# A change to a kernel

A Trainium2 kernel in raw Bass. Each change is traced through the code before it is run; then its result is given, and at the end why.

## The inputs

From the reference program:

~~~python
kernel_name = 'mk_adj_resnorm_d2_adj_r2_6af5ce'
_drawn_inputs = setup_inputs
def setup_inputs(seed: int=0):
    np.random.seed(seed)
    _w = jnp.asarray
    def _rec_inputs():
        import jax
        import jax.numpy as jnp
        _gk = jax.random.key(seed)
        x = -0.000929 + 1 * jax.random.normal(jax.random.fold_in(_gk, 1), (8, 2048, 64), jnp.float32)
        _a = jax.random.bernoulli(jax.random.fold_in(_gk, 2), 0.00390625, (8, 2048, 2048))
        _a = jnp.logical_or(_a, jnp.swapaxes(_a, -1, -2))
        _a = jnp.logical_or(_a, jnp.eye(2048, dtype=bool))
        _af = _a.astype(jnp.float32)
        _af = _af * jax.random.uniform(jax.random.fold_in(_gk, 3), (8, 2048, 2048), jnp.float32, 0.05, 1)
        adj = _af
        return (x, adj)
    x, adj = _rec_inputs()
    def _L0_gnn_setup():
        import jax, jax.numpy as jnp
        import numpy as np
        B, N, C, R = (4, 2048, 64, 16)
        EPS = 1e-12
        key = jax.random.key(seed)
        k_x, k_w, k_u = jax.random.split(key, 3)
        x = jax.random.normal(k_x, (B, N, C), dtype=jnp.float32)
        W = jax.random.uniform(k_w, (B, N, N), dtype=jnp.float32)
        U = 0.01 * jax.random.normal(k_u, (N, R), dtype=jnp.float32)
        w_scale = jnp.asarray(1.0, dtype=jnp.float32)
        return {'x': x, 'W': W, 'U': U, 'w_scale': w_scale}
    _L0_gnn_all = _L0_gnn_setup()
    _L0_gnn_in = {k: v for k, v in _L0_gnn_all.items() if k in ('U', 'w_scale')}
    del _L0_gnn_all
    def _L1_gnn_setup():
        import jax, jax.numpy as jnp
        import numpy as np
        B, N, F_IN, F_OUT = (128, 256, 64, 64)
        key = jax.random.key(seed)
        k1, k2, k3, k4 = jax.random.split(key, 4)
        stdv = 1.0 / np.sqrt(F_OUT)
        inp = jax.random.normal(k1, (B, N, F_IN), dtype=jnp.float32)
        adj = jax.random.uniform(k2, (B, N, N), dtype=jnp.float32)
        weight = jax.random.uniform(k3, (F_IN, F_OUT), minval=-stdv, maxval=stdv, dtype=jnp.float32)
        bias = jax.random.uniform(k4, (F_OUT,), minval=-stdv, maxval=stdv, dtype=jnp.float32)
        return {'input': inp, 'adj': adj, 'weight': weight, 'bias': bias}
    _L1_gnn_all = _L1_gnn_setup()
    _L1_gnn_in = {k: v for k, v in _L1_gnn_all.items() if k in ('weight', 'bias')}
    del _L1_gnn_all
    return {'x': x, 'adj': adj, 'L0_gnn_U': _L0_gnn_in['U'], 'L0_gnn_w_scale': _L0_gnn_in['w_scale'], 'L1_gnn_weight': _L1_gnn_in['weight'], 'L1_gnn_bias': _L1_gnn_in['bias']}
def setup_inputs(seed=0):
    import zlib
    import numpy as np
    out = dict(_drawn_inputs(seed))
    spreads = {}
    factors = {'L0_gnn_U': 64.0}
    for name, (base, spread) in spreads.items():
        noise = np.random.default_rng([zlib.crc32(name.encode()), seed]).standard_normal(out[name].shape)
        drawn = base * np.exp(spread * noise) if base else spread * noise
        out[name] = jnp.asarray(drawn.astype(out[name].dtype))
    for name, factor in factors.items():
        out[name] = (out[name] * factor).astype(out[name].dtype)
    return out
~~~

## The kernel

This version passes the check below.

~~~python
from contextlib import ExitStack
import concourse.bass as bass
from concourse import mybir
F32 = mybir.dt.float32
BF16 = mybir.dt.bfloat16
I32 = mybir.dt.int32
ALU = mybir.AluOpType
ACT = mybir.ActivationFunctionType
AX_X = mybir.AxisListType.X
P = 128
CHUNK = 4
CW = CHUNK * P
DEG_EPS = 1e-12
LN_EPS = 1e-5
LEFT_PARTS = (0, 0, 0, 1, 1, 1, 2, 2)
RIGHT_PARTS = (0, 1, 2, 0, 1, 2, 0, 1)
EARLY = 6
LEAD = 10
SPREAD = (6, 7, 4, 5, 0, 8, 9, 10, 11, 12, 13, 14, 15, 1, 2, 3)
BEHIND = (3, 2, 2, 2, 2, 2, 2, 1, 2, 1, 1, 1)
BY_ONES = 2
SPAN = 2 * CHUNK
FIRST = 4
CLEAR_AT = 1
KT = 6
Z_ORDER = (2, 0, 3, 1)
ROOT_GUESS = 0x5F3759DF
ROOT_ROUNDS = 3
ROOT_STEPS = 2 + 3 * ROOT_ROUNDS
DEG_STEPS = 3 + ROOT_STEPS
N0_STEPS = 8 + ROOT_STEPS
Y_READ = 1
N1_STEPS = 7 + ROOT_STEPS
def build_chunks(T):
    return [(j, g, list(range(CHUNK * g, min(CHUNK * g + CHUNK, j + 1)))) for j in range(T) for g in range(j // CHUNK + 1)]
def diagonal(i):
    return ("diagonal", i, list(range(i + 1, CHUNK * (i // CHUNK) + CHUNK)))
def above(g, i):
    return ("above", i, list(range(CHUNK * g, CHUNK * g + CHUNK)))
def mix_plan():
    def diagonals(i):
        return ("turn", [[diagonal(i), diagonal(i + 2)], [diagonal(i + 1), diagonal(i + 5)],
                         [diagonal(i + 4), diagonal(i + 6)]])
    def turn(*units):
        return ("turn", [[above(g, i)] for g, i in units])
    return [diagonals(0), ("spread_out",), turn((2, 0), (3, 0), (2, 1)),
            ("rows", 0, [8, 9, 10]),
            ("weight",), turn((3, 1), (2, 2), (3, 2)), ("turn_out",),
            ("rows", 0, [11, 12, 4]),
            turn((2, 3), (3, 3), (2, 4)),
            ("rows", 1, [0, 1]), ("rows", 0, [13]),
            turn((3, 4), (2, 5), (3, 5)), ("chunk", 0),
            ("rows", 1, [2, 3]),
            turn((2, 6), (3, 6), (2, 7)), ("chunk", 1),
            ("rows", 1, [4]), ("rows", 0, [14, 15]),
            turn((3, 7), (1, 0), (1, 1)), ("free", range(8, 16), 0, 8), ("chunk", 2),
            ("rows", 1, [5, 6, 7]),
            turn((1, 2), (1, 3), (3, 8)), ("chunk", 3),
            ("rows", 0, [0, 1, 5, 6, 7, 2, 3]), ("leave", 0),
            ("free", [4, 5, 6, 7], 0, 8), ("free", [0, 1, 2, 3], 0, 4),
            diagonals(8), ("turn_y",), ("norm", 0),
            ("rows", 1, [15, 8, 12]),
            turn((3, 9), (3, 10), (3, 11)),
            ("rows", 1, [13, 14]), ("free", [12, 13, 14, 15], 8, 16),
            ("rows", 1, [9, 10, 11]), ("leave", 1), ("norm", 1)]
def window_loads():
    return [("free", [8, 9, 10, 11], 8, 12)]
def chunk_groups(first, alone, chunks):
    return [list(range(first, first + alone))][:alone] + [list(range(c, c + 3)) for c in range(first + alone, len(chunks) - 2, 3)]
def window_plan(T, chunks):
    n = LEAD
    groups = chunk_groups(FIRST, 0, chunks)
    plan = [("piece", 0), ("piece", 1), ("turn", 0)] + [("piece", k) for k in range(2, n)]
    for group, behind in zip(groups, BEHIND):
        plan += [("chunk", c) for c in group] + [("gate", c) for c in group]
        for _ in range(behind):
            plan.append(("piece", n))
            n += 1
    return plan, n
def graph_layers(nc, x, adj, u, w_scale, weight, bias, out):
    B, N, C = x.shape
    R = u.shape[1]
    T = N // P
    G = T // CHUNK
    chunks = build_chunks(T)
    NCH = len(chunks)
    plan_of_mix = mix_plan()
    entries = [entry for step in plan_of_mix if step[0] == "turn" for entry in step[1]]
    units = [unit for entry in entries for unit in entry]
    fulls = [unit for unit in units if unit[0] == "above"]
    NE, NU, NF = len(entries), len(units), len(fulls)
    done_by = [sum(len(entry) for entry in entries[:e + 1]) for e in range(NE)]
    unit_at = {(unit[1], unit[2][0] // CHUNK): n for n, unit in enumerate(units)}
    slots = [(step[1], i) for step in plan_of_mix if step[0] == "rows" for i in step[2]]
    wanted = [(i, 2 * phase + half) for phase, i in slots for half in range(2)]
    tile_at = {u: n for n, u in enumerate(u for u in wanted if u in [(f[1], f[2][0] // CHUNK) for f in fulls])}
    NS = len([1 for phase, i in slots if (i, 2 * phase) not in tile_at or (i, 2 * phase + 1) not in tile_at]) - 2
    loads_behind = window_loads()
    reloads = [sum(step[0] == "free" and row in step[1] for step in plan_of_mix + loads_behind) for row in range(T)]
    PHASES = G // 2
    HALF = T // PHASES
    spread_order = list(SPREAD)
    freed = [n for n, m in enumerate(spread_order) if m >= EARLY]
    pieces = [(m, h) for m in spread_order for h in range(G // 2)]
    NP = len(pieces)
    ONES_FROM = T - BY_ONES
    spans = [(j, lo, min(lo + SPAN, j)) for j in range(1, ONES_FROM) for lo in range(0, j, SPAN)]
    SUMMED = len(spans)
    first_of_row = {}
    for c, (j, _, _) in enumerate(chunks):
        first_of_row.setdefault(j, c)
    adj_rows = adj.rearrange("b (r p) n -> b r p n", p=P)
    x_tiles = x.rearrange("b (t p) c -> b p t c", p=P)
    out_tiles = out.rearrange("b (t p) c -> b p t c", p=P)
    def place(row, par):
        return row if row >= EARLY or par == 0 else T + row
    def loads(row, b, t, n):
        again = reloads[row]
        return 16 * ((1 + again) * (b if row >= EARLY else t) + (1 if n == 1 else 1 + again))
    with ExitStack() as ctx:
        def sb(name, shape, dt=F32):
            return ctx.enter_context(nc.sbuf_tensor(name, shape, dt))
        def pb(name, shape, dt=F32):
            return ctx.enter_context(nc.psum_tensor(name, shape, dt))
        def sem(name):
            return ctx.enter_context(nc.semaphore(name))
        rows = sb("rows", [P, T + EARLY, N])
        xs = sb("xs", [P, 2, T, C])
        shared = sb("shared", [P, N])
        z = shared[:, 0:T * C].rearrange("p (t c) -> p t c", c=C)
        u_left = sb("u_left", [P, N], BF16)
        u_right = sb("u_right", [P, N], BF16)
        kt_more = sb("kt_more", [P, KT - 2, CW])
        kt = [shared[:, T * C:T * C + CW], shared[:, T * C + CW:T * C + 2 * CW]] + [kt_more[:, k, :] for k in range(KT - 2)]
        ut = sb("ut", [P, G // 2, CW])
        yt = ut
        sums = sb("sums", [P, CW])
        square = sb("square", [P, T, C])
        part = square[:, HALF:2 * HALF]
        ident = sb("ident", [P, P])
        ident_b = sb("ident_b", [P, P], BF16)
        ones = sb("ones", [P, 32])
        weight2 = sb("weight2", [P, P])
        bias_b = sb("bias_b", [P, 1, C])
        scale_b = sb("scale_b", [P, 1])
        row_sums = sb("row_sums", [P, T, G])
        row_sum = sb("row_sum", [P, T])
        deg = sb("deg", [P, T])
        deg_fix = sb("deg_fix", [P, T])
        d = sb("d", [P, T])
        d_out = sb("d_out", [P, T])
        n0_mean = sb("n0_mean", [P, HALF])
        n0_var = sb("n0_var", [P, HALF])
        n0_fix = sb("n0_fix", [P, HALF])
        n0_inv = sb("n0_inv", [P, HALF])
        n1_mean = sb("n1_mean", [P, T])
        n1_var = sb("n1_var", [P, T])
        n1_fix = sb("n1_fix", [P, T])
        n1_inv = sb("n1_inv", [P, T])
        zero = sb("zero", [P, 1])
        ps_a = pb("ps_a", [P, 2, CW])
        ps_t = pb("ps_t", [P, 2, CW])
        ps_o = pb("ps_o", [P, 2, CW])
        ps_c = pb("ps_c", [P, CW])
        ps_v = pb("ps_v", [P, CW])
        u_in = rows[:, T + 2, 0:T * R].rearrange("p (t r) -> p t r", r=R)
        u_rest = rows[:, T + 2, 512:512 + T * R].rearrange("p (t r) -> p t r", r=R)
        u_rest2 = rows[:, T + 2, 1024:1024 + T * R].rearrange("p (t r) -> p t r", r=R)
        u_part = rows[:, T + 2, 1536:1536 + 3 * T * R // 2].bitcast(BF16).rearrange("p (s t r) -> p s t r", s=3, r=R)
        u_stack = rows[:, T + 3, :].bitcast(BF16).rearrange("p (e t s r) -> p e t s r", e=2, t=T, r=R)
        adj_in = [sem(f"adj_in{r}") for r in range(T + EARLY)]
        x_in = [sem("x_in0"), sem("x_in1")]
        u_in_done = sem("u_in_done")
        const_in = sem("const_in")
        ident_0 = sem("ident_0")
        ident_1 = sem("ident_1")
        weight_zero = sem("weight_zero")
        const_set = sem("const_set")
        u_split = sem("u_split")
        left_stacked = sem("left_stacked")
        u_turned = sem("u_turned")
        u_ready = sem("u_ready")
        gate_ready = sem("gate_ready")
        gate_done = sem("gate_done")
        flip_ready = sem("flip_ready")
        sum_done = sem("sum_done")
        acc_step = sem("acc_step")
        sums_zero = sem("sums_zero")
        k_done = sem("k_done")
        col_ready = sem("col_ready")
        col_out = sem("col_out")
        col_turned = sem("col_turned")
        deg_step = sem("deg_step")
        z_ready = sem("z_ready")
        scale_done = sem("scale_done")
        kt_ready = sem("kt_ready")
        kt_done = sem("kt_done")
        kt_used = sem("kt_used")
        slot_done = sem("slot_done")
        y_ready = sem("y_ready")
        y_out = sem("y_out")
        y_turned = sem("y_turned")
        n0_step = sem("n0_step")
        x1_ready = sem("x1_ready")
        row_used = sem("row_used")
        u_out = sem("u_out")
        half_spread = sem("half_spread")
        o_ready = sem("o_ready")
        o_out = sem("o_out")
        f_ready = sem("f_ready")
        n1_step = sem("n1_step")
        n1_read = sem("n1_read")
        out_ready = sem("out_ready")
        stored = sem("stored")
        def by_node(a):
            return a.rearrange("q (p t) -> q p t", t=T)
        turn_banks = [ps_t[:, 0, :], ps_t[:, 1, :], ps_c[:, :], ps_o[:, 0, :]]
        gate_banks = [ps_a[:, 0, :], ps_a[:, 1, :], ps_v[:, :], ps_o[:, 1, :]]
        def since(b, c):
            return c if b == 0 else c - FIRST
        def bank(b, c):
            return since(b, c) % 3 if since(b, c) >= 0 else 3
        def by_tile(ps):
            return ps[:, :, :].rearrange("p b n -> p (b n)").bitcast(BF16).rearrange("q (t p) -> q p t", t=T)
        block = ctx.enter_context(nc.Block())
        @block.sync
        def _(sp):
            def load_row(b, t, par, row):
                sp.dma_start(rows[:, place(row, par), :], adj_rows[b, row]).then_inc(adj_in[place(row, par)], 16)
            def store(b, par):
                sp.wait_ge(out_ready, b + 1)
                sp.dma_start(out_tiles[b], xs[:, par]).then_inc(stored, 16)
            def behind_the_mix(b, t, par, spread_before=True, last=False):
                if not last:
                    if spread_before:
                        sp.wait_ge(row_used, T * b)
                    else:
                        sp.wait_ge(u_ready, 2)
                    for row in range(EARLY):
                        load_row(b + 1, t + par, 1 - par, row)
                if spread_before:
                    store(b - 1, 1 - par)
                turned, read, ended = 0, 0, 0
                for step in plan_of_mix:
                    if step[0] == "turn":
                        turned += len(step[1])
                    elif step[0] == "rows":
                        read += sum((i, 2 * step[1]) not in tile_at or (i, 2 * step[1] + 1) not in tile_at for i in step[2])
                    elif step[0] == "leave":
                        read, ended = read - 1, ended + 1
                    elif step[0] == "free":
                        sp.wait_ge(kt_ready, NE * b + turned)
                        sp.wait_ge(slot_done, NS * b + read)
                        if ended == 1:
                            sp.wait_ge(y_ready, PHASES * b + ended)
                        for row in step[1]:
                            load_again(b, par, row, step[2], step[3])
                sp.wait_ge(y_ready, PHASES * b + PHASES)
                for step in loads_behind:
                    if step[0] == "free":
                        for row in step[1]:
                            load_again(b, par, row, step[2], step[3])
                    elif not last:
                        load_next(b, t, par, step[1])
            def load_again(b, par, row, lo, hi):
                sp.dma_start(rows[:, place(row, par), lo * P:hi * P], adj_rows[b, row][:, lo * P:hi * P]).then_inc(
                    adj_in[place(row, par)], 16)
            def load_next(b, t, par, n):
                sp.wait_ge(row_used, T * b + freed[n] + 1)
                load_row(b + 1, t + par, 1 - par, spread_order[freed[n]])
            def behind_the_spread(b, t, par, spread_before=True):
                for n in range(sum(step[0] == "next" for step in loads_behind), T - EARLY):
                    load_next(b, t, par, n)
                if spread_before:
                    sp.wait_ge(stored, 16 * b)
                sp.dma_start(xs[:, 1 - par], x_tiles[b + 1]).then_inc(x_in[1 - par], 16)
            sp.dma_start(u_in, u.rearrange("(p t) r -> p t r", p=P)).then_inc(u_in_done, 16)
            for row in range(T):
                load_row(0, 0, 0, row)
            sp.dma_start(xs[:, 0], x_tiles[0]).then_inc(x_in[0], 16)
            behind_the_mix(0, 0, 0, spread_before=False)
            behind_the_spread(0, 0, 0, spread_before=False)
            for t in range(B // 2 - 1):
                behind_the_mix(2 * t + 1, t, 1)
                behind_the_spread(2 * t + 1, t, 1)
                behind_the_mix(2 * t + 2, t + 1, 0)
                behind_the_spread(2 * t + 2, t + 1, 0)
            behind_the_mix(B - 1, B // 2 - 1, 1, last=True)
            for h in range(G // 2):
                tiles = slice(h * T // 2, (h + 1) * T // 2)
                sp.wait_ge(out_ready, B + h)
                sp.dma_start(out_tiles[B - 1][:, tiles], xs[:, 0, tiles]).then_inc(stored, 16)
            sp.wait_ge(stored, 16 * (B + 1))
        @block.gpsimd
        def _(pool):
            pool.memset(ident[:, :], 0.0).then_inc(ident_0, 1)
            pool.wait_ge(ident_0, 1)
            pool.affine_select(out=ident[:, :], in_=ident[:, :], compare_op=ALU.not_equal, fill=1.0, base=0,
                               pattern=[[-1, P]], channel_multiplier=1).then_inc(ident_1, 1)
            def column_sums(b, par):
                base = SUMMED * b
                pool.wait_ge(sums_zero, b + 1)
                for n, (j, lo, hi) in enumerate(spans):
                    pool.wait_ge(k_done, NCH * b + first_of_row[j] + (hi - 1) // CHUNK + 1)
                    if n:
                        pool.wait_ge(acc_step, base + n)
                    acc = shared[:, lo * P:hi * P]
                    pool.tensor_tensor(acc, acc, rows[:, place(j, par), lo * P:hi * P], ALU.add).then_inc(acc_step, 1)
            column_sums(0, 0)
            column_sums(1, 1)
            for t in range(B // 2 - 1):
                column_sums(2 * t + 2, 0)
                column_sums(2 * t + 3, 1)
        @block.tensor
        def _(pe):
            def build_chunk(b, t, par, c):
                j, g, blocks = chunks[c]
                w = P * len(blocks)
                into = turn_banks[bank(b, c)]
                if first_of_row[j] == c:
                    pe.wait_ge(adj_in[place(j, par)], loads(j, b, t, 1))
                if since(b, c) >= 3:
                    pe.wait_ge(sum_done, NCH * b + c - 2)
                elif since(b, c) < 0 and c > 0:
                    pe.wait_ge(sum_done, NCH * b + c)
                elif since(b, c) < 0 and b > 1:
                    pe.wait_ge(n1_read, 2 * (b - 1))
                for k, i in enumerate(blocks):
                    last = pe.transpose(into[:, k * P:(k + 1) * P],
                                        rows[:, place(i, par), j * P:(j + 1) * P], ident[:, :])
                last.then_inc(flip_ready, 1)
            def gate_chunk(b, c):
                j, g, blocks = chunks[c]
                w = P * len(blocks)
                if since(b, c) >= 3:
                    pe.wait_ge(k_done, NCH * b + c - 2)
                elif since(b, c) < 0:
                    if c > 0:
                        pe.wait_ge(k_done, NCH * b + c)
                elif b > 0:
                    if since(b, c) < 2:
                        pe.wait_ge(y_out, PHASES * b)
                    else:
                        pe.wait_ge(n0_step, N0_STEPS * (PHASES * b - 1) + Y_READ)
                pe.matmul(gate_banks[bank(b, c)][:, 0:w], u_left[:, j * P:(j + 1) * P], u_right[:, g * CW:g * CW + w],
                          start=True, stop=True).then_inc(gate_ready, 1)
            def column_sums(b, par, j):
                if j == ONES_FROM:
                    pe.wait_ge(acc_step, SUMMED * (b + 1))
                    pe.wait_ge(sum_done, NCH * (b + 1))
                    for g in range(G):
                        pe.matmul(ps_c[32 * g:32 * g + 32, :], ones[:, :], shared[:, g * CW:(g + 1) * CW],
                                  start=True, stop=False, skip_group_check=True)
                for g in range(G):
                    w = min(CW, (j - CHUNK * g) * P)
                    pe.wait_ge(k_done, NCH * b + first_of_row[j] + g + 1)
                    last = pe.matmul(ps_c[32 * g:32 * g + 32, 0:w], ones[:, :],
                                     rows[:, place(j, par), g * CW:g * CW + w],
                                     start=False, stop=(j == T - 1), skip_group_check=True)
                if j == T - 1:
                    last.then_inc(col_ready, 1)
            def turn_sums(b):
                pe.wait_ge(col_out, b + 1)
                pe.wait_ge(k_done, NCH * (b + 1))
                if b > 0:
                    pe.wait_ge(n0_step, N0_STEPS * PHASES * b)
                for k in range(CHUNK):
                    last = pe.transpose(ps_v[:, k * P:(k + 1) * P], sums[:, k * P:(k + 1) * P], ident[:, :])
                last.then_inc(col_turned, 1)
            def turn_k(b, par, e):
                if e < 2:
                    pe.wait_ge(k_done, NCH * b + NCH)
                elif e == 2:
                    pe.wait_ge(col_out, b + 1)
                else:
                    pe.wait_ge(kt_done, NU * b + done_by[e - 3])
                lane = 0
                for _, i, cols in entries[e]:
                    for j in cols:
                        last = pe.transpose(turn_banks[e % 3][:, lane * P:(lane + 1) * P],
                                            rows[:, place(j, par), i * P:(i + 1) * P], ident[:, :])
                        lane += 1
                last.then_inc(kt_ready, 1)
            def product(b, par, phase, i, first, last):
                if phase == 0 or first:
                    pe.wait_ge(z_ready, G * b + G if phase else G * b + Z_ORDER.index(i // CHUNK) + 1)
                halves = sorted(range(2), key=lambda half: (i, 2 * phase + half) not in tile_at)
                for half in halves:
                    g = 2 * phase + half
                    if (i, g) in unit_at:
                        pe.wait_ge(kt_done, NU * b + unit_at[i, g] + 1)
                    if (i, g) in tile_at:
                        moving = kt[tile_at[i, g] % KT][:, :]
                    else:
                        moving = rows[:, place(i, par), g * CW:(g + 1) * CW]
                    product = pe.matmul(ps_a[C * half:C * half + C, phase, :], z[:, i], moving,
                                        start=first, stop=True, skip_group_check=True)
                    if (i, g) in tile_at:
                        product.then_inc(kt_used, 1)
                    elif last and half == halves[-1]:
                        product.then_inc(y_ready, 1)
                    elif half == halves[-1]:
                        product.then_inc(slot_done, 1)
            def mix_batch(b, par, spread_before):
                e, did = len(plan_of_mix[0][1]), [0] * PHASES
                for step in plan_of_mix[1:]:
                    if step[0] == "turn":
                        for _ in step[1]:
                            turn_k(b, par, e)
                            e += 1
                    elif step[0] == "rows":
                        phase = step[1]
                        for i in step[2]:
                            did[phase] += 1
                            product(b, par, phase, i, did[phase] == 1, did[phase] == T)
                    elif step[0] == "turn_y":
                        turn_y(b, 0)
                    elif step[0] == "chunk" and b < B - 1:
                        build_chunk(b + 1, (b + 1) // 2, 1 - par, step[1])
                        gate_chunk(b + 1, step[1])
                    elif step[0] in ("weight", "turn_out") and spread_before:
                        for h in range(G // 2):
                            (times_weight if step[0] == "weight" else turn_out)(b - 1, h)
            def turn_y(b, phase):
                pe.wait_ge(y_out, PHASES * b + phase + 1)
                if phase == 0:
                    pe.wait_ge(scale_done, b + 1)
                else:
                    pe.wait_ge(n0_step, N0_STEPS * (PHASES * b + phase - 1) + Y_READ)
                for k in range(CHUNK):
                    last = pe.transpose(ps_v[:, k * P:(k + 1) * P], yt[:, phase, k * P:(k + 1) * P], ident[:, :])
                last.then_inc(y_turned, 1)
            def piece(b, t, par, n):
                m, h = pieces[n]
                final = T - 1 if b == B - 1 else spread_order[-1]
                if n == 0 and b < B - 1:
                    pe.wait_ge(k_done, NCH * (b + 1) + FIRST)
                elif n == 0:
                    pe.wait_ge(n1_read, 2 * b)
                if h == 0 or b == B - 1:
                    pe.wait_ge(x1_ready, PHASES * b + m // HALF + 1)
                    pe.wait_ge(adj_in[place(m, par)], loads(m, b, t, 2))
                for q in range(2):
                    g = 2 * h + q
                    last = pe.matmul(ps_o[C * q:C * q + C, h, :], xs[:, par, m, :],
                                     rows[:, place(m, par), g * CW:(g + 1) * CW],
                                     start=(m == spread_order[0]), stop=(m == final), skip_group_check=True)
                if b == B - 1 and m == final:
                    last.then_inc(half_spread, 1)
                elif h == G // 2 - 1:
                    last.then_inc(row_used, 1)
            def times_weight(b, h):
                pe.wait_ge(u_out, 2 * b + h + 1)
                pe.wait_ge(const_in, 64)
                pe.matmul(ps_o[:, h, :], weight2[:, :], ut[:, h, :], start=True, stop=True,
                          skip_group_check=True).then_inc(o_ready, 1)
            def turn_out(b, h):
                pe.wait_ge(o_out, 2 * b + h + 1)
                for k in range(CHUNK):
                    last = pe.transpose(ps_o[:, h, k * P:(k + 1) * P], ut[:, h, k * P:(k + 1) * P], ident[:, :])
                last.then_inc(f_ready, 1)
            plan, planned = window_plan(T, chunks)
            def window(b, t, par):
                for what, n in plan:
                    if what == "piece":
                        piece(b, t, par, n)
                    elif what == "turn":
                        turn_y(b, PHASES - 1)
                    elif what == "chunk":
                        build_chunk(b + 1, t + par, 1 - par, n)
                    else:
                        gate_chunk(b + 1, n)
                close_build(b + 1, 1 - par)
                for n in range(planned, NP):
                    piece(b, t, par, n)
            def close_build(b, par):
                for j in range(ONES_FROM, T):
                    column_sums(b, par, j)
                turn_k(b, par, 0)
                turn_k(b, par, 1)
                turn_sums(b)
                turn_k(b, par, 2)
            pe.wait_ge(const_set, 4)
            pe.wait_ge(left_stacked, 3)
            for e, ps in enumerate((ps_a, ps_t)):
                target = ps[:, :, :].rearrange("p b n -> p (b n)").bitcast(BF16)
                if e == 1:
                    pe.wait_ge(u_split, 5 + 3)
                for tt in range(T):
                    last = pe.transpose(target[:, tt * P:(tt + 1) * P],
                                        u_stack[:, e, tt].rearrange("p s r -> p (s r)"), ident_b[:, :])
                last.then_inc(u_turned, 1)
            pe.wait_ge(u_ready, 2)
            pe.wait_ge(ident_1, 1)
            for c in range(0, NCH, 2):
                for k in (c, c + 1):
                    build_chunk(0, 0, 0, k)
                for k in (c, c + 1):
                    gate_chunk(0, k)
            close_build(0, 0)
            for b in range(B - 1):
                mix_batch(b, b % 2, b > 0)
                window(b, b // 2, b % 2)
            mix_batch(B - 1, 1, True)
            early = [n for n, (m, _) in enumerate(pieces) if m < HALF]
            late = [n for n, (m, _) in enumerate(pieces) if m >= HALF]
            order = [[n for n in some if pieces[n][1] == h] for some in (early, late) for h in range(G // 2)]
            for part, some in enumerate(order):
                for k, n in enumerate(some):
                    piece(B - 1, B // 2 - 1, 1, n)
                    if part == 0 and k == 1:
                        turn_y(B - 1, PHASES - 1)
                    if part == 3 and k == 1:
                        times_weight(B - 1, 0)
                    if part == 3 and k == 3:
                        turn_out(B - 1, 0)
            times_weight(B - 1, 1)
            turn_out(B - 1, 1)
        @block.scalar
        def _(act):
            def gate(b, c):
                w = P * len(chunks[c][2])
                act.wait_ge(gate_ready, NCH * b + c + 1)
                act.activation(gate_banks[bank(b, c)][:, 0:w], gate_banks[bank(b, c)][:, 0:w],
                               ACT.Sigmoid).then_inc(gate_done, 1)
            def degrees(b):
                act.wait_ge(col_ready, b + 1)
                act.copy(sums[:, :], ps_c[:, :]).then_inc(col_out, 1)
            def spread_out(b):
                act.wait_ge(row_used, T * b + T)
                for h in range(G // 2):
                    act.copy(ut[:, h, :], ps_o[:, h, :]).then_inc(u_out, 1)
            def leave_out(b, h):
                act.wait_ge(o_ready, 2 * b + h + 1)
                act.copy(ut[:, h, :], ps_o[:, h, :]).then_inc(o_out, 1)
            def mix_batch(b, spread_before):
                def turn(e):
                    act.wait_ge(kt_ready, NE * b + e + 1)
                    lane = 0
                    for kind, i, cols in entries[e]:
                        w = len(cols) * P
                        if kind == "above":
                            f = tile_at[i, cols[0] // CHUNK]
                            if f >= KT:
                                act.wait_ge(kt_used, NF * b + f - KT + 1)
                            to = kt[f % KT][:, :]
                        else:
                            to = rows[:, place(i, b % 2), cols[0] * P:(cols[-1] + 1) * P]
                        act.copy(to, turn_banks[e % 3][:, lane:lane + w]).then_inc(kt_done, 1)
                        lane += w
                def leave(phase):
                    act.wait_ge(y_ready, PHASES * b + phase + 1)
                    act.copy(yt[:, phase, :], ps_a[:, phase, :]).then_inc(y_out, 1)
                e = 0
                for step in plan_of_mix:
                    if step[0] == "turn":
                        for _ in step[1]:
                            turn(e)
                            e += 1
                    elif step[0] == "spread_out" and spread_before:
                        spread_out(b - 1)
                    elif step[0] == "weight" and spread_before:
                        for h in range(G // 2):
                            leave_out(b - 1, h)
                    elif step[0] == "chunk" and b < B - 1:
                        gate(b + 1, step[1])
                    elif step[0] == "leave":
                        leave(step[1])
            def clear_sums():
                act.copy(shared[:, :], zero[:, :].to_broadcast([P, N])).then_inc(sums_zero, 1)
            def build(b):
                for c in range(FIRST if b else 0, NCH):
                    gate(b, c)
                    if b and since(b, c) == CLEAR_AT:
                        clear_sums()
                degrees(b)
            act.wait_ge(weight_zero, 1)
            for q in range(2):
                half = slice(C * q, C * q + C)
                act.dma_start(weight2[half, half], weight).then_inc(const_in, 16)
            act.dma_start(bias_b[:, 0, :], bias.partition_broadcast(P)).then_inc(const_in, 16)
            act.dma_start(scale_b[:, :], w_scale.partition_broadcast(P)).then_inc(const_in, 16)
            act.wait_ge(u_split, 5)
            for part in range(3):
                slots = [s for s in range(len(LEFT_PARTS)) if LEFT_PARTS[s] == part]
                act.copy(u_stack[:, 0, :, slots[0]:slots[-1] + 1, :],
                         u_part[:, part].unsqueeze(2).to_broadcast([P, T, len(slots), R])).then_inc(left_stacked, 1)
            act.wait_ge(u_turned, 1)
            act.copy(by_node(u_left[:, :]), by_tile(ps_a)).then_inc(u_ready, 1)
            act.wait_ge(const_set, 4)
            clear_sums()
            build(0)
            mix_batch(0, False)
            build(1)
            for t in range(B // 2 - 1):
                mix_batch(2 * t + 1, True)
                build(2 * t + 2)
                mix_batch(2 * t + 2, True)
                build(2 * t + 3)
            mix_batch(B - 1, True)
            for h in range(G // 2):
                act.wait_ge(half_spread, h + 1)
                act.copy(ut[:, h, :], ps_o[:, h, :]).then_inc(u_out, 1)
                leave_out(B - 1, h)
        @block.vector
        def _(dve):
            def inverse_root(link, inv, v, fix):
                bits = inv.bitcast(I32)
                link(dve.tensor_scalar(bits, v.bitcast(I32), 1, None, ALU.logical_shift_right))
                link(dve.tensor_scalar(bits, bits, -1, ROOT_GUESS, ALU.mult, ALU.add))
                for _ in range(ROOT_ROUNDS):
                    link(dve.scalar_tensor_tensor(fix, v, -0.5, inv, ALU.mult, ALU.mult))
                    link(dve.tensor_tensor(fix, fix, inv, ALU.mult))
                    link(dve.scalar_tensor_tensor(inv, fix, 1.5, inv, ALU.add, ALU.mult))
            def add(b, par, c):
                j, g, blocks = chunks[c]
                w = P * len(blocks)
                k = rows[:, place(j, par), g * CW:g * CW + w]
                dve.wait_ge(flip_ready, NCH * b + c + 1)
                dve.tensor_tensor(k, k, turn_banks[bank(b, c)][:, 0:w], ALU.add).then_inc(sum_done, 1)
            def multiply(b, par, c):
                j, g, blocks = chunks[c]
                w = P * len(blocks)
                k = rows[:, place(j, par), g * CW:g * CW + w]
                dve.wait_ge(gate_done, NCH * b + c + 1)
                dve.wait_ge(sum_done, NCH * b + c + 1)
                dve.scalar_tensor_tensor(k, k, 1.0, gate_banks[bank(b, c)][:, 0:w], ALU.mult, ALU.mult,
                                         accum_out=row_sums[:, j, g:g + 1]).then_inc(k_done, 1)
            def build(b, par):
                for group in chunk_groups(FIRST, 0, chunks) if b else chunk_groups(0, 1, chunks):
                    for c in group:
                        add(b, par, c)
                    for c in group:
                        multiply(b, par, c)
            def degrees(b, t, par):
                base = DEG_STEPS * b
                dve.wait_ge(k_done, NCH * b + NCH)
                dve.tensor_reduce(row_sum[:, :], row_sums[:, :, :], AX_X, ALU.add).then_inc(deg_step, 1)
                dve.wait_ge(deg_step, base + 1)
                dve.wait_ge(col_turned, b + 1)
                col = ps_v[:, :].rearrange("p (k g r) -> p g k r", k=CHUNK, r=32)[:, :, :, 0]
                dve.tensor_tensor(deg[:, :].rearrange("p (g k) -> p g k", k=CHUNK),
                                  row_sum[:, :].rearrange("p (g k) -> p g k", k=CHUNK), col, ALU.add).then_inc(deg_step, 1)
                dve.wait_ge(deg_step, base + 2)
                dve.tensor_scalar(deg[:, :], deg[:, :], 0.5, DEG_EPS, ALU.mult, ALU.max).then_inc(deg_step, 1)
                dve.wait_ge(deg_step, base + 3)
                step = [3]
                def link(ins):
                    step[0] += 1
                    ins.then_inc(deg_step, 1)
                    dve.wait_ge(deg_step, base + step[0])
                inverse_root(link, d[:, :], deg[:, :], deg_fix[:, :])
                dve.wait_ge(x_in[par], 16 * t + 16)
                for g in Z_ORDER:
                    s = slice(CHUNK * g, CHUNK * g + CHUNK)
                    dve.tensor_tensor(z[:, s, :], xs[:, par, s, :],
                                      d[:, s].unsqueeze(2).to_broadcast([P, CHUNK, C]), ALU.mult).then_inc(z_ready, 1)
                dve.wait_ge(const_in, 64)
                dve.tensor_scalar(d_out[:, :], d[:, :], scale_b[:, 0:1], 0.5, ALU.mult, ALU.mult).then_inc(scale_done, 1)
                dve.wait_ge(scale_done, b + 1)
            def norm0(b, par, phase):
                base = N0_STEPS * (PHASES * b + phase)
                step = [0]
                def link(ins):
                    step[0] += 1
                    ins.then_inc(n0_step, 1)
                    dve.wait_ge(n0_step, base + step[0])
                s = slice(HALF * phase, HALF * phase + HALF)
                xv = xs[:, par, s, :]
                by_half = xv.rearrange("p (h k) c -> p h k c", h=2)
                y = ps_v[:, :].rearrange("p (k h c) -> p h k c", k=CHUNK, h=2)
                dv = d_out[:, s].rearrange("p (h k) -> p h k", h=2).unsqueeze(3).to_broadcast([P, 2, CHUNK, C])
                sq = square[:, 0:HALF]
                dve.wait_ge(y_turned, PHASES * b + phase + 1)
                link(dve.tensor_tensor(part.rearrange("p (h k) c -> p h k c", h=2), y, dv, ALU.mult))
                link(dve.tensor_tensor(xv, xv, part, ALU.add))
                link(dve.tensor_reduce(n0_mean[:, :], xv, AX_X, ALU.add))
                link(dve.tensor_scalar(n0_mean[:, :], n0_mean[:, :], 1.0 / C, None, ALU.mult))
                link(dve.tensor_tensor(xv, xv, n0_mean[:, :].unsqueeze(2).to_broadcast([P, HALF, C]), ALU.subtract))
                link(dve.tensor_tensor(sq, xv, xv, ALU.mult))
                link(dve.tensor_reduce(n0_var[:, :], sq, AX_X, ALU.add))
                link(dve.tensor_scalar(n0_var[:, :], n0_var[:, :], 1.0 / C, LN_EPS, ALU.mult, ALU.add))
                inverse_root(link, n0_inv[:, :], n0_var[:, :], n0_fix[:, :])
                dve.tensor_tensor(xv, xv, n0_inv[:, :].unsqueeze(2).to_broadcast([P, HALF, C]),
                                  ALU.mult).then_inc(x1_ready, 1)
                dve.wait_ge(x1_ready, PHASES * b + phase + 1)
            def norm1_first(b, par, h, to):
                dve.wait_ge(f_ready, 2 * b + h + 1)
                x1, s = [xs[:, v, h * T // 2:(h + 1) * T // 2, :].rearrange("p (q k) c -> p k q c", k=CHUNK)
                         for v in (par, to)]
                f = ps_o[:, h, :].rearrange("p (k q c) -> p k q c", k=CHUNK, c=C)
                dve.tensor_tensor(s, x1, f, ALU.add).then_inc(n1_read, 1)
                dve.wait_ge(n1_read, 2 * b + h + 1)
            def norm1(run, par, tiles):
                step = [0]
                size = tiles.stop - tiles.start
                def link(ins):
                    step[0] += 1
                    ins.then_inc(n1_step, 1)
                    dve.wait_ge(n1_step, N1_STEPS * run + step[0])
                xv = xs[:, par, tiles]
                mean, var, sq = n1_mean[:, tiles], n1_var[:, tiles], square[:, tiles]
                link(dve.tensor_tensor(xv, xv, bias_b[:, :, :].to_broadcast([P, size, C]), ALU.add))
                link(dve.tensor_reduce(mean, xv, AX_X, ALU.add))
                link(dve.tensor_scalar(mean, mean, 1.0 / C, None, ALU.mult))
                link(dve.tensor_tensor(xv, xv, mean.unsqueeze(2).to_broadcast([P, size, C]), ALU.subtract))
                link(dve.tensor_tensor(sq, xv, xv, ALU.mult))
                link(dve.tensor_reduce(var, sq, AX_X, ALU.add))
                link(dve.tensor_scalar(var, var, 1.0 / C, LN_EPS, ALU.mult, ALU.add))
                inv = n1_inv[:, tiles]
                inverse_root(link, inv, var, n1_fix[:, tiles])
                dve.tensor_tensor(xv, xv, inv.unsqueeze(2).to_broadcast([P, size, C]),
                                  ALU.mult).then_inc(out_ready, 1)
            def mix_batch(b, par, spread_before):
                if spread_before:
                    for h in range(G // 2):
                        norm1_first(b - 1, 1 - par, h, 1 - par)
                    norm1(b - 1, 1 - par, slice(0, T))
                for step in plan_of_mix:
                    if step[0] == "chunk" and b < B - 1:
                        add(b + 1, 1 - par, step[1])
                        multiply(b + 1, 1 - par, step[1])
                    elif step[0] == "norm":
                        norm0(b, par, step[1])
            dve.memset(weight2[:, :], 0.0).then_inc(weight_zero, 1)
            dve.memset(ones[:, :], 1.0).then_inc(const_set, 1)
            dve.memset(row_sums[:, :, :], 0.0).then_inc(const_set, 1)
            dve.memset(zero[:, :], 0.0).then_inc(const_set, 1)
            dve.wait_ge(ident_1, 1)
            dve.tensor_copy(ident_b[:, :], ident[:, :]).then_inc(const_set, 1)
            dve.wait_ge(const_set, 4)
            split = [0]
            def link(ins):
                split[0] += 1
                ins.then_inc(u_split, 1)
                dve.wait_ge(u_split, split[0])
            dve.wait_ge(u_in_done, 16)
            link(dve.tensor_copy(u_part[:, 0], u_in))
            link(dve.tensor_tensor(u_rest, u_in, u_part[:, 0], ALU.subtract))
            link(dve.tensor_copy(u_part[:, 1], u_rest))
            link(dve.tensor_tensor(u_rest2, u_rest, u_part[:, 1], ALU.subtract))
            link(dve.tensor_copy(u_part[:, 2], u_rest2))
            for lo in range(0, len(RIGHT_PARTS), 3):
                hi = min(lo + 3, len(RIGHT_PARTS))
                link(dve.tensor_copy(u_stack[:, 1, :, lo:hi, :],
                                     u_part[:, 0:hi - lo].rearrange("p s t r -> p t s r")))
            dve.wait_ge(u_turned, 2)
            dve.tensor_copy(by_node(u_right[:, :]), by_tile(ps_t)).then_inc(u_ready, 1)
            dve.wait_ge(u_ready, 2)
            build(0, 0)
            degrees(0, 0, 0)
            mix_batch(0, 0, False)
            build(1, 1)
            degrees(1, 0, 1)
            for t in range(B // 2 - 1):
                mix_batch(2 * t + 1, 1, True)
                build(2 * t + 2, 0)
                degrees(2 * t + 2, t + 1, 0)
                mix_batch(2 * t + 2, 0, True)
                build(2 * t + 3, 1)
                degrees(2 * t + 3, t + 1, 1)
            mix_batch(B - 1, 1, True)
            dve.wait_ge(stored, 16 * (B - 1))
            for h in range(G // 2):
                tiles = slice(h * T // 2, (h + 1) * T // 2)
                norm1_first(B - 1, 1, h, 0)
                norm1(B - 1 + h, 0, tiles)
_INS = ["x", "adj", "L0_gnn_U", "L0_gnn_w_scale", "L1_gnn_weight", "L1_gnn_bias"]
def kernel(**inputs):
    import numpy as _np
    import concourse.bacc as _bacc
    from concourse import mybir as _mybir
    from concourse.bass_utils import run_bass_kernel_spmd as _run
    nc = _bacc.Bacc("TRN2", target_bir_lowering=False, num_devices=1, dynamic_dma_scratch_size=2048)
    arrays, args = {}, []
    for name in _INS:
        a = _np.ascontiguousarray(inputs[name])
        if a.ndim == 0:
            a = a.reshape(1)
        arrays[f"in_{name}"] = a
        args.append(nc.dram_tensor(f"in_{name}", a.shape, _mybir.dt.from_np(a.dtype), kind="ExternalInput").ap())
    out = nc.dram_tensor("out", inputs["x"].shape, F32, kind="ExternalOutput").ap()
    graph_layers(nc, *args, out)
    r = _run(nc, [arrays], core_ids=[0])
    return r.results[0]["out"]
~~~

## The check

Each version is built for the chip and then run in the instruction-level simulator with its race detector on. The run must end, and the outputs must be finite and agree with the reference within bounds. A version can fail by a data race, a semaphore race, a deadlock, NaN or inf, wrong values, a read of memory that it has not written, or a refusal by the build. The simulator fills memory that was never written with NaN and refuses most reads of bytes that still belong to an earlier tile.

## Change 1, to the kernel above

~~~diff
--- before.py
+++ after.py
@@ -19,10 +19,12 @@
 SPREAD = (6, 7, 4, 5, 0, 8, 9, 10, 11, 12, 13, 14, 15, 1, 2, 3)
 BEHIND = (3, 2, 2, 2, 2, 2, 2, 1, 2, 1, 1, 1)
 BY_ONES = 2
+HEAD_BY_ONES = 2
 SPAN = 2 * CHUNK
 FIRST = 4
 CLEAR_AT = 1
 KT = 6
+ON_TENSOR = (11, 14, 17, 20, 23, 26, 29, 32, 35, 37)
 Z_ORDER = (2, 0, 3, 1)
 ROOT_GUESS = 0x5F3759DF
 ROOT_ROUNDS = 3
@@ -103,9 +105,12 @@
     freed = [n for n, m in enumerate(spread_order) if m >= EARLY]
     pieces = [(m, h) for m in spread_order for h in range(G // 2)]
     NP = len(pieces)
-    ONES_FROM = T - BY_ONES
-    spans = [(j, lo, min(lo + SPAN, j)) for j in range(1, ONES_FROM) for lo in range(0, j, SPAN)]
-    SUMMED = len(spans)
+    def ones_from(b):
+        return T - (BY_ONES if b else HEAD_BY_ONES)
+    def spans(b):
+        return [(j, lo, min(lo + SPAN, j)) for j in range(1, ones_from(b)) for lo in range(0, j, SPAN)]
+    def summed_by(b):
+        return sum(len(spans(k)) for k in range(b + 1))
     first_of_row = {}
     for c, (j, _, _) in enumerate(chunks):
         first_of_row.setdefault(j, c)
@@ -219,7 +224,11 @@
         def since(b, c):
             return c if b == 0 else c - FIRST
         def bank(b, c):
-            return since(b, c) % 3 if since(b, c) >= 0 else 3
+            return since(b, c) % ring(b) if since(b, c) >= 0 else 3
+        def ring(b):
+            return 3 if b else 4
+        def added(b, c):
+            return NCH * b + c + 1 - sum(1 for k in ON_TENSOR if b or k <= c)
         def by_tile(ps):
             return ps[:, :, :].rearrange("p b n -> p (b n)").bitcast(BF16).rearrange("q (t p) -> q p t", t=T)
         block = ctx.enter_context(nc.Block())
@@ -298,9 +307,9 @@
             pool.affine_select(out=ident[:, :], in_=ident[:, :], compare_op=ALU.not_equal, fill=1.0, base=0,
                                pattern=[[-1, P]], channel_multiplier=1).then_inc(ident_1, 1)
             def column_sums(b, par):
-                base = SUMMED * b
+                base = summed_by(b - 1)
                 pool.wait_ge(sums_zero, b + 1)
-                for n, (j, lo, hi) in enumerate(spans):
+                for n, (j, lo, hi) in enumerate(spans(b)):
                     pool.wait_ge(k_done, NCH * b + first_of_row[j] + (hi - 1) // CHUNK + 1)
                     if n:
                         pool.wait_ge(acc_step, base + n)
@@ -319,21 +328,29 @@
                 into = turn_banks[bank(b, c)]
                 if first_of_row[j] == c:
                     pe.wait_ge(adj_in[place(j, par)], loads(j, b, t, 1))
-                if since(b, c) >= 3:
-                    pe.wait_ge(sum_done, NCH * b + c - 2)
+                summed = b == 0 and c in ON_TENSOR
+                if since(b, c) >= ring(b):
+                    before = c - ring(b)
+                    if b == 0 and before in ON_TENSOR:
+                        pe.wait_ge(k_done, before + 1)
+                    else:
+                        pe.wait_ge(sum_done, added(b, before))
                 elif since(b, c) < 0 and c > 0:
-                    pe.wait_ge(sum_done, NCH * b + c)
+                    pe.wait_ge(sum_done, added(b, c - 1))
                 elif since(b, c) < 0 and b > 1:
                     pe.wait_ge(n1_read, 2 * (b - 1))
                 for k, i in enumerate(blocks):
                     last = pe.transpose(into[:, k * P:(k + 1) * P],
                                         rows[:, place(i, par), j * P:(j + 1) * P], ident[:, :])
+                if summed:
+                    last = pe.matmul(into[:, 0:w], ident[:, :], rows[:, place(j, par), g * CW:g * CW + w],
+                                     start=False, stop=True, skip_group_check=True)
                 last.then_inc(flip_ready, 1)
             def gate_chunk(b, c):
                 j, g, blocks = chunks[c]
                 w = P * len(blocks)
-                if since(b, c) >= 3:
-                    pe.wait_ge(k_done, NCH * b + c - 2)
+                if since(b, c) >= ring(b):
+                    pe.wait_ge(k_done, NCH * b + c - ring(b) + 1)
                 elif since(b, c) < 0:
                     if c > 0:
                         pe.wait_ge(k_done, NCH * b + c)
@@ -345,13 +362,13 @@
                 pe.matmul(gate_banks[bank(b, c)][:, 0:w], u_left[:, j * P:(j + 1) * P], u_right[:, g * CW:g * CW + w],
                           start=True, stop=True).then_inc(gate_ready, 1)
             def column_sums(b, par, j):
-                if j == ONES_FROM:
-                    pe.wait_ge(acc_step, SUMMED * (b + 1))
-                    pe.wait_ge(sum_done, NCH * (b + 1))
+                if j == ones_from(b):
+                    pe.wait_ge(acc_step, summed_by(b))
+                    pe.wait_ge(sum_done, added(b, NCH - 1))
                     for g in range(G):
                         pe.matmul(ps_c[32 * g:32 * g + 32, :], ones[:, :], shared[:, g * CW:(g + 1) * CW],
                                   start=True, stop=False, skip_group_check=True)
-                for g in range(G):
+                for g in range((j - 1) // CHUNK + 1):
                     w = min(CW, (j - CHUNK * g) * P)
                     pe.wait_ge(k_done, NCH * b + first_of_row[j] + g + 1)
                     last = pe.matmul(ps_c[32 * g:32 * g + 32, 0:w], ones[:, :],
@@ -474,7 +491,7 @@
                 for n in range(planned, NP):
                     piece(b, t, par, n)
             def close_build(b, par):
-                for j in range(ONES_FROM, T):
+                for j in range(ones_from(b), T):
                     column_sums(b, par, j)
                 turn_k(b, par, 0)
                 turn_k(b, par, 1)
@@ -521,8 +538,13 @@
             def gate(b, c):
                 w = P * len(chunks[c][2])
                 act.wait_ge(gate_ready, NCH * b + c + 1)
-                act.activation(gate_banks[bank(b, c)][:, 0:w], gate_banks[bank(b, c)][:, 0:w],
-                               ACT.Sigmoid).then_inc(gate_done, 1)
+                to = gate_banks[bank(b, c)][:, 0:w]
+                if b == 0 and c in ON_TENSOR:
+                    n = ON_TENSOR.index(c)
+                    if n >= KT - 2:
+                        act.wait_ge(k_done, ON_TENSOR[n - KT + 2] + 1)
+                    to = kt_more[:, n % (KT - 2), 0:P * len(chunks[c][2])]
+                act.activation(to, gate_banks[bank(b, c)][:, 0:w], ACT.Sigmoid).then_inc(gate_done, 1)
             def degrees(b):
                 act.wait_ge(col_ready, b + 1)
                 act.copy(sums[:, :], ps_c[:, :]).then_inc(col_out, 1)
@@ -613,6 +635,8 @@
                     link(dve.tensor_tensor(fix, fix, inv, ALU.mult))
                     link(dve.scalar_tensor_tensor(inv, fix, 1.5, inv, ALU.add, ALU.mult))
             def add(b, par, c):
+                if b == 0 and c in ON_TENSOR:
+                    return
                 j, g, blocks = chunks[c]
                 w = P * len(blocks)
                 k = rows[:, place(j, par), g * CW:g * CW + w]
@@ -623,8 +647,13 @@
                 w = P * len(blocks)
                 k = rows[:, place(j, par), g * CW:g * CW + w]
                 dve.wait_ge(gate_done, NCH * b + c + 1)
-                dve.wait_ge(sum_done, NCH * b + c + 1)
-                dve.scalar_tensor_tensor(k, k, 1.0, gate_banks[bank(b, c)][:, 0:w], ALU.mult, ALU.mult,
+                left, gate = k, gate_banks[bank(b, c)][:, 0:w]
+                if b == 0 and c in ON_TENSOR:
+                    dve.wait_ge(flip_ready, c + 1)
+                    left, gate = turn_banks[bank(b, c)][:, 0:w], kt_more[:, ON_TENSOR.index(c) % (KT - 2), 0:w]
+                else:
+                    dve.wait_ge(sum_done, added(b, c))
+                dve.scalar_tensor_tensor(k, left, 1.0, gate, ALU.mult, ALU.mult,
                                          accum_out=row_sums[:, j, g:g + 1]).then_inc(k_done, 1)
             def build(b, par):
                 for group in chunk_groups(FIRST, 0, chunks) if b else chunk_groups(0, 1, chunks):
~~~

### Trace

1. The diff, hunk by hunk.
   - Constants: `HEAD_BY_ONES = 2` and `ON_TENSOR`, ten chunk numbers.
   - `ones_from(b)`, `spans(b)` and `summed_by(b)` replace `ONES_FROM`, `spans` and `SUMMED`.
   - `ring(b)` gives batch 0 four banks, adding `ps_o` half 0 to the turn banks and half 1 to the gate banks. `added(b, c)` recounts `sum_done`.
   - Pool `column_sums`: new base and span list for `acc_step`.
   - PE `build_chunk`: new waits on `k_done` or `sum_done`, and for `ON_TENSOR` chunks of batch 0 a matmul `ident` × `rows` with `start=False`, after the transposes and into the same turn bank.
   - PE `gate_chunk`: ring-dependent `k_done` wait.
   - PE `column_sums` and `close_build`: new thresholds and a new bound on the `g` loop.
   - ACT `gate`: for those chunks the sigmoid goes to `kt_more`.
   - DVE `add`: returns early for those chunks. DVE `multiply`: reads the turn bank and `kt_more`.

2. Constants. With N = 2048, T = 16, G = 4 and NCH = 40. Row starts are 0, 1, 2, 3, 4, 6, 8, 10, 12, 15, 18, 21, 24, 28, 32, 36. `ON_TENSOR` therefore names 11 = (row 7, blocks 4..7), 14 = (8, block 8), 17 = (9, 8..9), 20 = (10, 8..10), 23 = (11, 8..11), 26 = (12, 8..11), 29 = (13, 4..7), 32 = (14, 0..3), 35 = (14, 12..14), 37 = (15, 4..7). Only chunk 14 has a single block.

3. Span counts. `HEAD_BY_ONES` equals `BY_ONES`, so `ones_from` is 14 for every batch and `summed_by(b)` is the old `SUMMED * (b + 1)`. `summed_by(-1)` sums an empty range to 0. In `column_sums`, `(j - 1) // CHUNK + 1` is 4 for j = 14 and j = 15, as before. No change in behaviour here.

4. `sum_done` counts. DVE increments it once per chunk not in `ON_TENSOR` in batch 0, which is 30 times. `added(0, 0)` = 1, `added(0, 10)` = 11, `added(0, 12)` = 12, `added(0, 39)` = 30. For b = 1, c = 0 it is 40 + 1 - 10 = 31, the first add of batch 1. Each value is the count just after that chunk's add, and one engine increments in order. The counts close.

5. Bank reuse in batch 0. Chunk 4 goes to bank 0 and waits `sum_done` ≥ 1. Chunk 15 reuses bank 3 after chunk 11, which is in `ON_TENSOR`, and waits `k_done` ≥ 12, the multiply that reads the turn bank. Chunk 39 follows 35 and waits `k_done` ≥ 36. Gates wait `k_done` ≥ c - 3. The multiply of c - 4 waited `gate_done`, so ACT's read of the bank is covered as well. No bank collision appears.

6. Does `ps_o` clash at the handover to batch 1? Chunk 0 of batch 1 goes to bank 3 with no wait of its own for the bank when b = 1. PE has earlier passed `turn_k(0, 0, 0)`, which does `pe.wait_ge(k_done, NCH * b + NCH)` = 40. Chunk 39's add and multiply, the last readers of `ps_o`, precede that count. For `ps_c`, `column_sums` waits `sum_done` ≥ 30, which includes the add of chunk 38, the last user of bank 2. Both uses are ordered.

7. Can batch 0 deadlock? DVE takes [0], [1, 2, 3], [4, 5, 6] and so on to [37, 38, 39], adding a whole group before multiplying it. For a group c..c+2, build c + 2 waits on chunk c - 2, and at most gate c + 1 precedes it on PE, which needs `k_done` of chunk c - 3. Both lie in earlier groups. If c + 2 is even, gate c + 2 sits behind build c + 3, which needs chunk c - 1, also earlier. The last group asks build 39 for `k_done` ≥ 36, which is chunk 35 of the previous group. No cycle.

8. `kt_more` as gate storage. n = 0..3 use slots 0..3. n = 4 (chunk 23) waits `k_done` ≥ `ON_TENSOR[0] + 1` = 12, and n = 9 (chunk 37) waits `ON_TENSOR[5] + 1` = 27. DVE reads only after `gate_done`. ACT's later `turn` copies into `kt` come after `kt_ready`, which PE gives only after `k_done` = 40. Written widths equal read widths. `shared`, the accumulator, is not touched.

9. New operands. `multiply` has one PSUM tensor input, the turn bank, and one SBUF input, `kt_more`, within the Trainium skill's limit of one PSUM tensor input per VectorE instruction. The PE matmul takes two fp32 SBUF operands and at most 512 columns, one bank. It reads row j's own chunk before `flip_ready`, and the multiply that overwrites that chunk waits `flip_ready` ≥ c + 1. The row was awaited through `adj_in` at its first chunk. Legal and ordered.

10. Does the matmul really add onto the transposes? The lines are

    `last = pe.transpose(into[:, k * P:(k + 1) * P], ...)` for each block, then `pe.matmul(into[:, 0:w], ident[:, :], ..., start=False, stop=True, ...)`.

    The Trainium skill's PSUM page states that a matmul without `first_mm` adds where `has_written` is set and overwrites where it is clear, and that `first_mm` clears the bits over the whole 2 KiB bank on the quadrants written, whatever columns the output covers.

11. Which flag does `pe.transpose` carry? The call shows none. The passing code reuses `ps_t` for fp32 transposes chunk after chunk with no memset, and needs plain values each time. The skill says an fp32 transpose sets its bits, so without `first_mm` it would be expected to add onto the previous chunk. The passing results point to `first_mm` on every transpose. That is an inference, although the skill's remark that four packed transposes "all with psum_accumulate_flags=0x1" are fine because nothing accumulates fits it.

12. Chunk 11 by hand: w = 512, four transposes into `ps_o[:, 0, :]`. k = 0 clears the bank's bits and sets columns 0..127. k = 1 clears again and sets 128..255, leaving 0..127 clear with data intact. k = 2 and k = 3 do the same. At the end only columns 384..511 have the bit set. The `start=False` matmul then overwrites columns 0..383 with row 7's own adjacency and adds only in 384..511. `multiply` therefore forms `A * gate` instead of `(A + A^T) * gate` in three blocks of four.

13. The same for the others. Chunk 14 has one block and comes out right. Chunk 17 loses block 8, chunk 20 loses two blocks, 23, 26, 29, 32 and 37 lose three each, and 35 loses two. All words are finite and written, so neither NaN nor an unwritten read follows.

14. Does the error reach the output? The wrong K feeds `row_sums`, the column sums, `d`, and the mix through both the stored lower blocks and their `turn_k` transposes. Adjacency is random and not symmetric in value, so whole transposed terms are missing for many edges of batch 0. The norm does not remove that, and the spread and second norm carry it to `out[0]`. The deviation is far above rounding.

15. Weighing. Waits, ring counts, bank reuse and `kt_more` ordering close, so no race or deadlock precedes the fault. The accumulation onto several packed transposes is wrong on every schedule if each transpose starts its own group, which step 11 infers. The remaining doubt is how the builder flags a transpose and how wide its clear is in the simulator. The forecast is finite wrong values in batch 0.

Verdict before the run: it gives wrong values (chance of passing: 24 in 100).

### Result

The version passed the check.

## Why change 1 passed

A near version failed with a data race:

~~~text
PsumBankConflict: PSUM bank conflict (core 0): PE WRITE(ps_c) and the earlier DVE READ(ps_c) both use PSUM bank 6, partitions 0-31, and nothing orders them: the earlier instruction is DVE instruction #83 and engine PE is only synchronized with DVE instructions through #81.
[cut]
~~~

From that version to this one:

~~~diff
--- before.py
+++ after.py
@@ -20,9 +20,10 @@
 BEHIND = (3, 2, 2, 2, 2, 2, 2, 1, 2, 1, 1, 1)
 BY_ONES = 2
+HEAD_BY_ONES = 2
 SPAN = 2 * CHUNK
 FIRST = 4
 CLEAR_AT = 1
 KT = 6
-ON_TENSOR = (11, 14, 17, 20, 23, 26, 29, 32, 35, 38)
+ON_TENSOR = (11, 14, 17, 20, 23, 26, 29, 32, 35, 37)
 Z_ORDER = (2, 0, 3, 1)
 ROOT_GUESS = 0x5F3759DF
@@ -105,7 +106,10 @@
     pieces = [(m, h) for m in spread_order for h in range(G // 2)]
     NP = len(pieces)
-    ONES_FROM = T - BY_ONES
-    spans = [(j, lo, min(lo + SPAN, j)) for j in range(1, ONES_FROM) for lo in range(0, j, SPAN)]
-    SUMMED = len(spans)
+    def ones_from(b):
+        return T - (BY_ONES if b else HEAD_BY_ONES)
+    def spans(b):
+        return [(j, lo, min(lo + SPAN, j)) for j in range(1, ones_from(b)) for lo in range(0, j, SPAN)]
+    def summed_by(b):
+        return sum(len(spans(k)) for k in range(b + 1))
     first_of_row = {}
     for c, (j, _, _) in enumerate(chunks):
@@ -304,7 +308,7 @@
                                pattern=[[-1, P]], channel_multiplier=1).then_inc(ident_1, 1)
             def column_sums(b, par):
-                base = SUMMED * b
+                base = summed_by(b - 1)
                 pool.wait_ge(sums_zero, b + 1)
-                for n, (j, lo, hi) in enumerate(spans):
+                for n, (j, lo, hi) in enumerate(spans(b)):
                     pool.wait_ge(k_done, NCH * b + first_of_row[j] + (hi - 1) // CHUNK + 1)
                     if n:
@@ -359,11 +363,11 @@
                           start=True, stop=True).then_inc(gate_ready, 1)
             def column_sums(b, par, j):
-                if j == ONES_FROM:
-                    pe.wait_ge(acc_step, SUMMED * (b + 1))
+                if j == ones_from(b):
+                    pe.wait_ge(acc_step, summed_by(b))
                     pe.wait_ge(sum_done, added(b, NCH - 1))
                     for g in range(G):
                         pe.matmul(ps_c[32 * g:32 * g + 32, :], ones[:, :], shared[:, g * CW:(g + 1) * CW],
                                   start=True, stop=False, skip_group_check=True)
-                for g in range(G):
+                for g in range((j - 1) // CHUNK + 1):
                     w = min(CW, (j - CHUNK * g) * P)
                     pe.wait_ge(k_done, NCH * b + first_of_row[j] + g + 1)
@@ -488,5 +492,5 @@
                     piece(b, t, par, n)
             def close_build(b, par):
-                for j in range(ONES_FROM, T):
+                for j in range(ones_from(b), T):
                     column_sums(b, par, j)
                 turn_k(b, par, 0)
~~~

The place that breaks most easily is the handover of `ps_c` to the column sums. In batch 0, `bank` is `c % 4`, so chunks 2, 6, ..., 38 use `ps_c`. At j = 14 PE waits `pe.wait_ge(sum_done, added(b, NCH - 1))`, which is 30, then writes `ps_c` with `start=True`. That wait counts adds only, so it orders no DVE instruction that comes after the last add. DVE's last group is [37, 38, 39], with adds before multiplies.

Here 38 is outside `ON_TENSOR`. Its last read of `ps_c` is its add, which precedes chunk 39's add, the thirtieth increment. Chunks 14 and 26, which do use `ps_c` from the tensor path, are multiplied in earlier groups.

The near version listed 38 in place of 37. Chunk 38 then had no add, and its multiply read `ps_c` after add 39. The message fits: PE writes `ps_c` on partitions 0-31 (g = 0), synchronized through DVE #81, while the read is #83. Counted from 1 without the waits, DVE issues 14 setup instructions, 29 adds and 37 multiplies before add 39, so add 39 is #81, multiply 37 is #82 and multiply 38 is #83. Chunk 37 uses bank 1, `ps_t`; its next writer, `turn_k` with e = 1, waits `k_done` 40.

The rule comes from the message and the PSUM skill page: two engines on one bank and quadrant must be ordered. The hunk recasting `ones_from` keeps that wait and the same values.

The trace in hindsight. Step 6 closed the `ps_c` risk correctly. The forecast failed at step 15. Step 11 inferred that every `pe.transpose` carries `first_mm`, from the fact that the passing kernel reuses `ps_t`; step 12 then let each transpose clear the earlier blocks' bits, so that `start=False` would overwrite them.

The run contradicts the forecast drawn from that chain: the outputs agreed with the reference within bounds. Which link failed, the flag of a transpose, the extent of the clear or the step from wrong blocks to values outside the bounds, is not shown. The printed code does not give the flag, and step 11 worded it as an inference. The PSUM skill page says that `first_mm` clears the whole bank on the quadrants written, and a chip was not run. Step 15 was right that no race or deadlock comes up, but its forecast that the check would fail on wrong values was false.

To carry over. When some chunks lose the add that used to free a PSUM bank, find the new last reader of each bank, and check that the wait before the bank's next writer counts that reader, especially in the last group. Do not rest a forecast of wrong values on an accumulation fault alone: the check compares the outputs with the reference within bounds.
